# A change to a kernel

A Trainium2 kernel in raw Bass. Each change is traced through the code before it is run; then its result is given, and at the end why.

## The inputs

From the reference program:

~~~python
kernel_name = 'mk_xattn_ffn_d2_seqx_r4_72fc23'
~~~

The reference program's inputs, by name, type and shape:

~~~text
x: float32 [4, 512, 256]
ctx_1024: float32 [4, 512, 256]
L0_xattn_Wq: float32 [256, 256]
L0_xattn_bq: float32 [256]
L0_xattn_Wk: float32 [256, 256]
L0_xattn_bk: float32 [256]
L0_xattn_Wv: float32 [256, 256]
L0_xattn_bv: float32 [256]
L0_xattn_Wo: float32 [256, 256]
L0_xattn_bo: float32 [256]
L0_ffn_W_up: float32 [1024, 256]
L0_ffn_W_down: float32 [256, 1024]
L0_ffn_W_q: float32 [512, 256]
L0_ffn_keys: float32 [4, 64, 2, 64]
L0_ffn_down_embed: float32 [1024, 256]
L0_ffn_up_embed: float32 [1024, 256]
L1_xattn_Wq: float32 [256, 256]
L1_xattn_Wk: float32 [256, 256]
L1_xattn_Wv: float32 [256, 256]
L1_ffn_ln_gamma: float32 [256]
L1_ffn_ln_beta: float32 [256]
L1_ffn_gate_w: float32 [8, 256]
L1_ffn_w1: float32 [8, 512, 256]
L1_ffn_w2: float32 [8, 256, 512]
~~~

## The kernel

This version passes the check below. Parts that the changes do not touch are left out, as marked.

~~~python
from collections import Counter, namedtuple
from contextlib import ExitStack
import numpy as np
import concourse.bass as bass
from concourse import mybir
ALU = mybir.AluOpType
ACT = mybir.ActivationFunctionType
AX = mybir.AxisListType.X
F32 = mybir.dt.float32
F32R = mybir.dt.float32r
F16 = mybir.dt.float16
U32 = mybir.dt.uint32
P = 128
B, T, D = 4, 512, 256
TT, KC = T // P, D // P
H, DH = 16, 16
HG = 4
NG = H // HG
NU = NG * TT
# ... lines 20 to 27 left out
LASTU = B * NU
# ... lines 29 to 52 left out
XW = D + ME + 2
# ... lines 54 to 115 left out
BUSY = {LASTU + 5: 2, LASTU + 13: 3}
STEPS = (range(-HG, LASTU + 9), range(-HG, LASTU + 18))
# ... lines 118 to 121 left out
def attention_jobs():
    n, count, table, at, turn, last = 0, {"a": 0, "d": 0}, [], {}, Counter(), {}
    rounded = 0
    for L in range(2):
        steps = {}
        def add(U, kind, b, i, half=None):
# ... lines 128 to 131 left out
            if L == 0 and U != "first" and U > LASTU:
# ... lines 133 to 145 left out
        for U in STEPS[L]:
# ... lines 147 to 158 left out
            scores = [("s", n // (4 * NU), n % (4 * NU), None) for n in range(scored, min(scored + more, 4 * LASTU))]
# ... lines 160 to 162 left out
            if U >= 6 and U % 4 == 2 and U - 6 < LASTU:
# ... lines 164 to 172 left out
            if U % 4 == 1 and 1 < U < LASTU - 3:
# ... lines 174 to 200 left out
class Own:
    def __init__(self, eng, sem):
        self.eng, self.sem, self.k = eng, sem, 0
    def __call__(self, ins):
        ins.then_inc(self.sem, 1)
        self.k += 1
    def wait(self):
        self.eng.wait_ge(self.sem, self.k)
def build(nc, a, out):
    ctx = ExitStack()
    with ctx:
        sb = lambda name, shape, dt=F32: ctx.enter_context(nc.sbuf_tensor(name, shape, dt))
        sem = lambda name: ctx.enter_context(nc.semaphore(name))
# ... lines 214 to 216 left out
        wx = nc.dram_tensor("expert_weights_split", (ME, P, EW), F32, kind="Internal").ap()
        w_first = sb("w_first", [P, 4, KC, D])
        wo = w_first[:, 3]
        wq, wk, wv = [[w_first[:, i], sb(f"w{name}1", [P, KC, D])] for i, name in enumerate("qkv")]
        gw = sb("gw", [P, KC, ME + 1])
        gcol = sb("gcol", [P, 2 * KC])
        gbc = sb("gbc", [P, 2, ME])
        gwb = sb("gwb", [P, KC, ME])
        bqk = sb("bqk", [P, 2, KC])
        bvc = sb("bvc", [P, KC])
        bo_bc = sb("bo_bc", [P, D])
        last_up = sb("last_up", [P, D])
        ident = sb("ident", [P, P])
        ones = sb("ones", [P, P])
        near = sb("near", [P, P])
        before16 = sb("before16", [P, P], F16)
        ones16 = sb("ones16", [P, P], F16)
        tab = sb("tab", [P, NTAB])
        zero = sb("zero", [P, XW])
        x_tok = sb("x_tok", [P, B, TT, D])
        on = sb("on", [P, TT, D])
        oT = sb("oT", [P, T])
        negmax = sb("negmax", [P, 2, HG * TT])
        m_sb = sb("m_sb", [HG * TT, 2, P], F32R)
# ... lines 241 to 246 stand in the diff
        eps = sb("eps", [P, 1])
        scratch = sb("scratch", [P, 1])
        mv1 = sb("mv1", [P, NTL, 2])
        rstd1 = sb("rstd1", [P, NTL])
        mag = sb("mag", [P, RH])
        thr = sb("thr", [P, RING, RH])
        negm = sb("negm", [P, RING, RH])
        zz = sb("zz", [P, RH])
        rz = sb("rz", [P, RING, RH])
        hdc = sb("hdc", [P, RING])
        wc = sb("wc", [P, NTL])
        early = ctx.enter_context(ExitStack())
        eb = lambda name, shape, dt=F32: early.enter_context(nc.sbuf_tensor(name, shape, dt))
        sq = eb("sq", [P, NPAIR, T], F32R)
        sk = eb("sk", [P, NPAIR, T], F32R)
        pt = eb("pt", [P, 8, T])
        v_aug = eb("v_aug", [P, 2, TT, H, 32])
        hl = eb("hl", [P, 4, 2, T], F32R)
        ctxT = eb("ctxT", [P, 2, KC, T])
        xnT = eb("xnT", [P, KC, T])
        xn = eb("xn", [P, TT, D])
        wret = eb("wret", [P, 2, KC, RH * 2 * NK], F32R)
        moe_w = eb("moe_w", [P, 2, 2 * MC * D])
        sel = eb("sel", [2 * NK, 2 * NX * YK], F32R)
# ... lines 271 to 286 left out
        pay = sb("pay", [P, 2, TT, XW])
        xnT3 = sb("xnT3", [P, KC, T])
        mv3 = sb("mv3", [P, TT, 2])
        vv = sb("vv", [P, 2, TT])
        rs3 = sb("rs3", [P, 2, TT])
# ... lines 292 to 299 left out
        pick = sb("pick", [P, 2, TT, ME])
        pick16 = sb("pick16", [P, TT, ME], F16)
# ... lines 302 to 368 left out
        order4 = ring_order()
        pair_of = lambda item: ps[:, 2 + 2 * (pairs[item] % 2):4 + 2 * (pairs[item] % 2), :].rearrange("p a t -> p (a t)")
        s_x = [sem(f"x_in{b}") for b in range(B)]
        s_ctx = [sem(f"ctx_in{i}") for i in range(2)]
        s_wk = sem("key_weights_in"); s_wqk = sem("query_weights_in"); s_w = sem("weights_in"); s_late = sem("late_weights_in"); s_ci = sem("consts_in")
        s_selin = sem("selector_in"); s_sel = sem("selector_ready")
        s_conv = sem("consts_ready"); s_ms = sem("memsets_done"); s_fps = sem("first_pairs_psum"); s_fpl = sem("first_pairs_high"); s_fp = sem("first_pairs_stacked"); s_fb = sem("first_pairs_bias_in"); s_wf = sem("first_weights_arranged")
        s_wrl = sem("wret_split"); s_gi = sem("gate_weights_scaled"); s_wr = sem("ret_weights_in"); s_dk = sem("first_key_rows_written"); s_rows_in = sem("row_patterns_in"); s_crow = sem("const_rows_ready"); s_crowp = sem("const_rows_ready_later"); s_one = sem("one_row_ready"); s_rowin = sem("one_rows_in")
        s_bo_bc = sem("bo_ready"); s_va0 = sem("v_pads_ready")
        s_lnv = sem("ln_var"); s_lnd = sem("ln_sd"); s_rstd = sem("ln_rstd"); s_ln = sem("ln_out"); s_ln0 = sem("ln_out_first")
        s_job = sem("job_psum"); s_jd = sem("job_emptied_dve"); s_ja = sem("job_emptied_act")
        s_hi = sem("qk_high"); s_dw = sem("rows_written"); s_ld = [sem(f"stack_in{g}") for g in range(NG)]
        s_mr = [sem(f"max_rows_in{i}") for i in range(2)]
        s_st = sem("scoresT_psum"); s_e = sem("probs_ready")
        s_pv = sem("pv_psum"); s_near = sem("near_bias_applied"); s_nr = sem("near_bias_ready"); s_oT = sem("o_copied"); s_xb = sem("x_plus_bo"); s_res = sem("residual_added")
        s_n1 = sem("ln1_out"); s_wh = sem("weights_hi"); s_wl = sem("down_weights_split"); s_wl2 = sem("up_weights_split")
        s_front = sem("front_psum"); s_fe = sem("front_emptied"); s_xsl = sem("x_split")
        s_top = sem("top8_ready"); s_small = sem("top8_exp"); s_rz = sem("top8_sum"); s_cl = sem("clamped_pairs"); s_wc = sem("clamped_weight")
        s_tl = sem("sim_lo")
        s_S = sem("logit_psum"); s_pe = sem("p_exp"); s_pm = sem("p_masked")
        s_hd = sem("hd_psum"); s_u = sem("u_ready"); s_w4 = sem("expert_weights"); s_sum = sem("heads_added"); s_pown = sem("pool_own")
        s_f = sem("ff_psum"); s_fs = sem("ff_silu"); s_pre = sem("first_rows_low"); s_fd = sem("ff_down"); s_yu = sem("y_up"); s_x2 = sem("x2_ready")
        s_bh = sem("first_tiles_high"); s_v1 = sem("ln1_seed"); s_r1 = sem("ln1_rstd"); s_cn = sem("first_norm_out"); s_v2 = sem("ln2_seed"); s_r2 = sem("ln2_rstd")
        s_zero = sem("expert_rows_zeroed"); s_tab = sem("tables_in");
# ... lines 393 to 399 stand in the diff
        s_up = sem("up_psum"); s_gelu = sem("gelu_ready"); s_t2 = sem("gelu_turned")
        s_gh = sem("gelu_hi"); s_gl = sem("gelu_split"); s_dn = sem("down_psum")
        s_meta = sem("tile_rows_out"); s_y = sem("y_scaled"); s_yo = [sem(f"y_sent{i}") for i in range(3)]
        s_yin = [sem(f"y_in{i}") for i in range(4)]; s_fin = sem("out_ready")
        s_o = sem("out_stored")
        s_own = sem("dve_own")
        NQK, NW, NLATE, NCI = 2, 6, 9, 2
        x_split = lambda p: (s_jd, at[0, "nx", 0, p].done) if p < 2 else (s_xsl, p - 1)
        t_split = lambda n: (s_jd, at[0, "nt", 0, n].done) if n < 2 else (s_tl, n - 1)
        kcut = lambda w: w.rearrange("(k p) n -> p k n", p=P)
        rows_out = lambda n: 128 * n - 64
        tokens_of = lambda job: slice(0, T) if job.half is None else slice(T // 2 * job.half, T // 2 * (job.half + 1))
        tokens = lambda v: v.rearrange("(t p) d -> p t d", p=P)
        block = ctx.enter_context(nc.Block())
        @block.sync
        def _(sp):
            def load_ctx(L, b):
                if L == 0 and b >= 2:
                    sp.wait_ge(s_job, at[0, "v", b - 2, 1].n + 1)
                if L == 1 and b < 2:
                    sp.wait_ge(s_job, at[0, "v", b + 2, 1].n + 1)
                if L == 1 and b == 2:
                    sp.wait_ge(s_front, front["v", 0, 1] + 1)
                if L == 1 and b == 3:
# ... lines 424 to 436 left out
            def load_stacks(L, b, g):
                if b:
                    sp.wait_ge(s_st, 2 * (LASTU * L + NU * (b - 1) + 4 * g + 3) + 2)
# ... lines 440 to 447 left out
            def load_max(L, b, g):
                n = NG * (B * L + b) + g
# ... lines 450 to 453 left out
            def first_rows():
# ... lines 455 to 462 left out
                for g in range(NG):
# ... lines 464 to 469 left out
                for g in range(NG):
# ... lines 471 to 486 left out
            sp.dma_start(x_tok[:, 0], tokens(a["x"][0])).then_inc(s_x[0], 16)
# ... lines 488 to 495 left out
            for b in range(1, B):
                sp.dma_start(x_tok[:, b], tokens(a["x"][b])).then_inc(s_x[b], 16)
# ... lines 498 to 504 left out
            sp.wait_ge(s_dk, 64)
            sp.wait_ge(s_crowp, 2)
            for s in range(2):
                stack(0, 0, 1, s, sk)
            sp.wait_ge(s_dw, rows_out(1))
            for s in range(2):
                stack(0, 0, 1, s, sq)
            load_max(0, 0, 0)
            sp.wait_ge(s_crowp, 4)
            for g in range(2, NG):
                for s in range(2):
                    stack(0, 0, g, s, sk)
                    stack(0, 0, g, s, sq)
            sp.dma_start(st_sel, a["c_sel"]).then_inc(s_selin, 16)
            attention(0)
            load_ctx(1, 0)
            load_ctx(1, 1)
            xg_rows = xg.rearrange("(p k) w -> p k w", p=P)
            for i in range(4):
                n = XROWS // P
                k0, k1 = n * i // 4, n * (i + 1) // 4
                sp.dma_start(xg_rows[:, k0:k1, :], zero[:].unsqueeze(1).broadcast_to([P, k1 - k0, XW])).then_inc(s_zero, 16)
            first_rows()
            attention(1)
# ... lines 529 to 540 stand in the diff
                sp.dma_start(xr[:, j % 3, :], xg[bass.ds(row, P), :]).then_inc(s_xr[j % 3], 16)
            sp.wait_ge(s_dn, NTILE)
            for i in range(3):
                sp.wait_ge(s_yo[i], 16 * len(range(i, NTILE, 3)))
            for b in range(B):
                for i in range(2):
                    sp.dma_start(yfin[:, b, i], tokens(yg[NTOK * i + T * b:NTOK * i + T * (b + 1), :])).then_inc(s_yin[b], 16)
            for b in range(B):
                sp.wait_ge(s_fin, b + 1)
                sp.dma_start(tokens(out[b]), x_tok[:, b]).then_inc(s_o, 16)
            sp.wait_ge(s_o, 16 * B)
        @block.gpsimd
        def _(pool):
            fills = [(st_rows, 0.0), (eps[:], EPS), (ones[:], 1.0), (v_aug[:], 0.0), (v_aug[:, :, :, :, DH:DH + 1], 1.0),
                     (ones16[:], 1.0), (zero[:], 0.0), (gw[:, :, ME:ME + 1], 1.0 / D)]
            for i, (dst, value) in enumerate(fills):
                if i:
                    pool.wait_ge(s_ms, i)
                pool.memset(dst, value).then_inc(s_ms, 1)
            for dst, src in (
                (bo_bc[:], a["bo"].rearrange("(a n) -> a n", a=1).broadcast_to([P, D])), (bvc[:], a["bv"]),
                (gw[:, :, 0:ME], kcut(a["gate"])), (gcol[:, 0:KC], a["gamma"]),
                (gcol[:, KC:2 * KC], a["beta"]), (wo[:], kcut(a["wo0"])),
            ):
# ... lines 565 to 582 left out
            def norm(L, b, blocks=range(TT)):
# ... lines 584 to 589 left out
                for t in blocks:
                    pool.tensor_scalar(xn[:, t, :], x_tok[:, b, t, :], mv[:, b, t, 0:1], rstd[:, b, t:t + 1],
                                       ALU.subtract, ALU.mult).then_inc(s_ln, 1)
            def add_bo(b):
# ... lines 594 to 598 left out
                pool.tensor_tensor(x_tok[:, b], x_tok[:, b], bo_bc[:].unsqueeze(1).broadcast_to([P, TT, D]), ALU.add).then_inc(s_xb, 1)
# ... lines 600 to 658 left out
            for U in range(LASTU):
# ... lines 660 to 754 left out
            def ln3_newton(b):
                half = root[:, 0, 0:2 * TT]
                pool.wait_ge(s_seed, b + 1)
                for i in range(NEWTON):
                    own(pool.tensor_tensor(half, flat(rs3), flat(rs3), ALU.mult))
# ... lines 760 to 764 left out
                    own(pool.tensor_tensor(flat(rs3), flat(rs3), half, ALU.mult))
                    own.wait()
                pool.sem_inc(s_rs3, 1)
            def norm3(b):
                pool.wait_ge(s_rs3, b + 1)
                if b >= 2:
                    pool.wait_ge(s_sent[b % 2], 16 * 2 * TT)
                for t in range(TT):
                    pool.tensor_scalar(pay[:, b % 2, t, 0:D], x_tok[:, b, t, :], mv3[:, t, 0:1], rs3[:, 0, t:t + 1],
                                       ALU.subtract, ALU.mult).then_inc(s_ln3, 1)
            def send_rows(b, blocks):
                pool.wait_ge(s_ln3, TT * (b + 1))
                pool.wait_ge(s_rows, b + 1)
                pool.wait_ge(s_zero, 64)
                for t in blocks:
                    for s in range(2):
                        pool.indirect_dma_start(xg, bass.IndirectOffsetOnAxis(ap=rowi[:, b, s, t:t + 1], axis=0), pay[:, b % 2, t, :], None,
                                                bounds_check=XROWS - 1, oob_is_err=False).then_inc(s_sent[b % 2], 16)
            norm(1, 1)
            for U in STEPS[1]:
                if U >= 6 and U % 4 == 2 and U - 6 < LASTU - 4:
                    b, g = divmod((U - 6) // 4, NG)
                    cols = slice(64 * g, 64 * g + 64)
                    pool.wait_ge(s_jd, at[1, "ot", b, g].done)
                    pool.tensor_tensor(x_tok[:, b, :, cols], x_tok[:, b, :, cols], on[:, :, cols], ALU.add).then_inc(s_res, 1)
                if U == 2:
                    rstd2_newton(2, 4)
                if U in (7, 23):
                    norm(1, 2 + (U - 7) // NU)
                b, part = divmod(U - 21, NU)
                if 0 <= b < B - 1 and part == 0:
                    ln3_newton(b)
                    norm3(b)
                b, part = divmod(U - 33, NU)
# ... lines 799 to 805 stand in the diff
                        pool.wait_ge(s_rowin, 16 * 2)
                    load_expert((U - 11) // 8, (U - 11) // 2 % 4)
                if U in range(41, 57, 2):
                    if U == 41:
                        pool.wait_ge(s_job, at[1, "v", B - 1, 1].n + 1)
                        pool.wait_ge(s_dw, rows_out(2 * B))
                    load_expert(2 + (U - 41) // 8, (U - 41) // 2 % 4)
            for j in range(NTILE):
                if j == 0:
                    pool.wait_ge(s_tile, 1)
                pool.wait_ge(s_meta, j + 1)
                pool.wait_ge(s_y, j + 1)
                pool.indirect_dma_start(yg, bass.IndirectOffsetOnAxis(ap=dest[:, j:j + 1], axis=0), yo[:, j % 3, :], None,
                                        bounds_check=2 * NTOK - 1, oob_is_err=False).then_inc(s_yo[j % 3], 16)
        @block.scalar
        def _(act):
            for dst, src in ((wk[0][:], kcut(a["wk0"])), (bqk[:, 1, :], a["bk"])):
                act.dma_start(dst, src).then_inc(s_wk, 16)
            for dst, src in ((wq[0][:], kcut(a["wq0"])), (bqk[:, 0, :], a["bq"]), (wv[0][:], kcut(a["wv0"]))):
                act.dma_start(dst, src).then_inc(s_wqk, 16)
            def empty(L, job):
                act.wait_ge(s_job, job.n + 1)
                src = ps[:, job.bank, :]
                if job.kind == "xt":
# ... lines 830 to 855 left out
                if job.kind in "kq":
# ... lines 857 to 864 left out
                    if L == 0:
                        if job.kind == "q" and job.b == 0:
                            act.wait_ge(s_conv, 2)
                        act.activation(dst, src, ACT.Identity, bias=bqk[:, which, job.i:job.i + 1]).then_inc(s_hi, 1)
                    else:
                        act.activation(dst, src, ACT.Relu).then_inc(s_hi, 1)
            def attention(L):
                if L == 0:
                    first_pairs("k")
                for job in table[L]["first"]:
                    if job.kind == "k" and job.i == 0:
                        act.wait_ge(s_ci, 16 * NCI)
                        act.activation(near[:], st_dist, ACT.Exp, scale=-BIAS).then_inc(s_nr, 1)
# ... lines 878 to 880 left out
                for U in STEPS[L]:
                    Ug = LASTU * L + U
# ... lines 883 to 887 left out
                    if L == 0 and U == LASTU:
                        act.wait_ge(s_late, 16 * 8)
                        act.wait_ge(s_wxo[1], 16 * ME // 2)
                        act.copy(downs[0], wdown_e[:]).then_inc(s_wh, 1)
                    if U >= 5 and U % 4 == 1 and U - 5 < LASTU:
                        n = (Ug - 5) // 4
                        act.wait_ge(s_pv, 4 * n + 4)
                        if U > 5:
                            act.wait_ge(s_job, at[L, "ot", (U - 9) // NU, (U - 9) % NU // 4].n + 1)
                        act.copy(oT[:], ps[:, OBANK, :]).then_inc(s_oT, 1)
                    if L == 0 and U == LASTU + 1:
                        expand(0, 0)
                        expand(0, 1)
                        small_exp(0)
                        expand(0, 2)
                        expand(0, 3)
                    if L == 0 and U == 0:
                        act.wait_ge(s_nr, 1)
                        act.wait_ge(s_crowp, 4)
                    if L == 0 and U in (3, 4):
                        cols = slice(NX * YK * (U - 3), NX * YK * (U - 2))
                        act.wait_ge(s_selin, 16)
                        act.copy(sel[:, cols], st_sel[:, cols]).then_inc(s_sel, 1)
                    if L == 0 and U == 24:
                        act.copy(one_row[0:1, 0, :].rearrange("p (a t) -> p a t", t=P), ones[0:1, :].unsqueeze(1).broadcast_to([1, T // P, P])).then_inc(s_one, 1)
# ... lines 913 to 918 stand in the diff
                                act.wait_ge(s_pv, Ug - 1)
                            act.wait_ge(s_st, 2 * Ug + half + 1)
                            act.activation(pt[:, 4 * (U % 2) + 2 * half:4 * (U % 2) + 2 * half + 2, :],
                                           ps[:, 2 + 2 * half:4 + 2 * half, :], ACT.Exp, scale=(BIAS, SCALE)[L]).then_inc(s_e, 1)
                        if half == 0:
                            for job in table[L][U]:
                                if job.kind in ("xt", "k", "q", "v", "on", "gt", "wr", "gb", "nx", "nt"):
                                    empty(L, job)
            def first_pairs(kind):
                which = int(kind == "k")
                act.wait_ge(s_fb, 16 * 2)
                if kind == "q":
                    act.wait_ge(s_conv, 3)
                for e in range(2):
                    n = 2 * (1 - which) + e
                    act.wait_ge(s_fps, n + 1)
                    act.activation(first_high[:, n, :], ps[:, 2 + n, :], ACT.Identity, bias=bfirst[:, which, 1, e:e + 1],
                                   scale=low_rows[:, which:which + 1]).then_inc(s_fpl, 1)
            def first_query_rows(s):
                act.wait_ge(s_jd, at[0, "q", 0, s].done)
                dst = rows[0, 0, s].rearrange("l p t -> p l t")
                act.dma_start(dst[:, 0:2, :], hl[:, s].bitcast(F32)).then_inc(s_dw, 16)
                act.dma_start(dst[:, 2, :], hl[:, s, 0].bitcast(F32)).then_inc(s_dw, 16)
            act.wait_ge(s_ms, 2)
            act.wait_ge(s_lnv, 1)
            act.activation(sd[:], mv[:, 0, :, 1], ACT.Sqrt, bias=eps[:]).then_inc(s_lnd, 1)
# ... lines 945 to 964 left out
            def expand(n, h):
# ... lines 966 to 973 left out
                act.activation(weight(n, h), pair_of(("S", n, h)), ACT.Exp, bias=negm[:, n % RING, h:h + 1]).then_inc(s_pe, 1)
# ... lines 975 to 981 left out
            def weight_silu(n, h):
# ... lines 983 to 985 left out
                act.activation(weight(n, h), weight(n, h), ACT.Silu, scale=rz[:, n % RING, h:h + 1]).then_inc(s_w4, 1)
            def clamped_silu(n):
                act.wait_ge(s_cl, n + 1)
                flat = e64[:, n % RING].rearrange("p h i j -> p (h i j)")
                act.activation(flat, flat, ACT.Silu, scale=hdc[:, n % RING:n % RING + 1], accum_out=wc[:, n:n + 1]).then_inc(s_wc, 1)
# ... lines 991 to 1064 left out
            def scale(j):
# ... lines 1066 to 1069 left out
                act.activation(yo[:, j % 3, :], ps[:, 6 + j % 2, 0:D], ACT.Copy, scale=wsel[:, j:j + 1]).then_inc(s_y, 1)
            act.wait_ge(s_tile, 1)
            tile_hi(0)
            for j in range(NTILE):
# ... lines 1074 to 1076 left out
                if j >= 1:
                    scale(j - 1)
                gelu_hi(j)
            scale(NTILE - 1)
        @block.tensor
        def _(pe):
# ... lines 1083 to 1093 left out
            def extra(L, job, part):
# ... lines 1095 to 1098 left out
                if job.kind in ("xt", "on", "gt") and part == 0:
                    src = {"xt": xn, "on": on, "gt": x_tok[:, b]}[job.kind]
                    if job.kind == "on":
                        pe.wait_ge(s_jd, at[L, "ot", b, NG - 1].done)
                    for t in range(TT):
                        if job.kind == "xt" and i == 0:
                            pe.wait_ge(s_ln if b else s_ln0, TT * ((B - 1) * L + b - 1 if b else L) + t + 1)
                        if job.kind == "gt" and i == 0 and t == 0:
                            pe.wait_ge(s_res, NG * (b + 1))
# ... lines 1108 to 1149 left out
                if job.kind == "rk" and part == 0:
                    pe.wait_ge(s_pick, b + 1)
                    for t in range(TT + 1):
                        for u in range(min(t + 1, TT)):
                            ins = pe.matmul(dst[:, t * ME:(t + 1) * ME], (before16 if u == t else ones16)[:], pick16[:, u, :],
# ... lines 1155 to 1187 left out
            def scores_by_key(L, U, half):
                b, u = divmod(U, NU)
                g, c = divmod(u, TT)
                n = NG * (B * L + b) + g
                if c == 0 and half == 0:
                    pe.wait_ge(s_mr[n % 2], 32 * (n // 2 + 1))
                if U:
                    pe.wait_ge(s_e, 2 * (LASTU * L + U - 1) + half + 1)
# ... lines 1196 to 1200 left out
            def values(L, U):
                b, u = divmod(U, NU)
                g, c = divmod(u, TT)
                Ug = LASTU * L + U
# ... lines 1205 to 1218 left out
            def turn_out(L, job):
                bank_free(job)
                pe.wait_ge(s_oT, NG * (B * L + job.b) + job.i + 1)
# ... lines 1222 to 1224 left out
            def keep_busy(count):
                for i in range(count):
                    pe.matmul(ps[:, 5, :].rearrange("p (a t) -> p a t", t=P), ones[:], ones[:].unsqueeze(1).broadcast_to([P, 512 // P, P]), start=True, stop=True)
            def turn_max(L, job):
                bank_free(job)
                pe.wait_ge(s_jd, at[L, "s", job.b, 16 * job.i + 15].done)
                n = NG * (B * L + job.b) + job.i
# ... lines 1232 to 1238 left out
            def attention(L):
                if L == 0:
                    pe.wait_ge(s_ms, 3)
                    keep_busy(6)
# ... lines 1243 to 1262 left out
                for U in STEPS[L]:
# ... lines 1264 to 1266 left out
                    if L and U in BUSY:
                        keep_busy(BUSY[U])
                    if L == 0 and U == LASTU + 1:
                        pe.wait_ge(s_e, 2 * LASTU)
# ... lines 1271 to 1273 left out
                    if L == 0 and U == LASTU + 4:
                        for bank in (0, 1):
                            emptied_by(max(job for job in at.values() if job.n < at[0, "ot", B - 1, NG - 1].n and job.bank == bank))
# ... lines 1277 to 1286 left out
                    keys = 0 <= U < LASTU
# ... lines 1288 to 1307 left out
                    if 1 <= U <= LASTU:
# ... lines 1309 to 1464 left out
                    similarity(s + 2)
                if s == 15:
                    first_values(1)
                if y >= 0:
                    add_experts(y, range(3, 6))
                if s:
                    logits(s, 3)
                if s % 2 and (s + 3) // 2 < NTL // 2:
                    turn_norm((s + 3) // 2)
                if s in (13, 14):
                    first_projection("k", s - 13)
                if s == 15:
                    first_xt(0)
                if y >= 0:
                    add_experts(y, range(6, EC))
                if s == 15:
                    first_xt(1)
                if s:
                    ff_up(s - 1)
                if 2 <= s + 1 < NTL:
                    turn_sim(s + 1)
                if s == 15:
                    first_projection("q", 0)
                    first_projection("q", 1)
# ... lines 1489 to 1495 stand in the diff
                    pe.wait_ge(s_xl, j - 1)
                for k in range(KC):
                    ins = pe.transpose(ps[:, j % 2, k * P:(k + 1) * P], xr[:, j % 3, k * P:(k + 1) * P], ident[:])
                ins.then_inc(s_t1, 1)
            def up(j, w):
                if j < ME:
                    pe.wait_ge(s_wx[j], 16 if j >= 4 else 64)
                pe.wait_ge(s_xl, j + 1)
                if j >= 2:
                    pe.wait_ge(s_gelu, j - 1)
                for k in range(KC):
                    ins = products(ps[:, 2 + j % 2, :], lambda i: xhl[:, j % 2, i, k * P:(k + 1) * P],
                                   lambda i: wexp[:, bass.ds(w + (i * KC + k) * MF, MF)], k == 0, k == KC - 1)
                ins.then_inc(s_up, 1)
            def turn_gelu(j):
                pe.wait_ge(s_gelu, j + 1)
                if j >= 2:
                    pe.wait_ge(s_gl, j - 1)
                for f in range(MC):
                    ins = pe.transpose(ps[:, 4 + j % 2, f * P:(f + 1) * P], gg[:, j % 2, f * P:(f + 1) * P], ident[:])
                ins.then_inc(s_t2, 1)
            def down(j, w):
                pe.wait_ge(s_gl, j + 1)
                if j >= 2:
# ... lines 1520 to 1539 left out
        def _(dve):
# ... lines 1541 to 1544 left out
            def stats(slots, src, blocks):
                for t in blocks:
                    own(dve.bn_stats(st6[:, slots + t, :], src[:, t, :]))
            def moments(slots, into):
                own.wait()
                for t in range(TT):
                    own(dve.bn_aggr(into[:, t, :], st6[:, slots + t, :]))
                own.wait()
# ... lines 1553 to 1569 left out
            def empty(L, job):
# ... lines 1571 to 1573 left out
                if job.kind == "s":
                    v, r = divmod(i, 4)
                    n = NG * (B * L + b) + v // 4
# ... lines 1577 to 1594 left out
                if job.kind == "m":
                    n = NG * (B * L + b) + i
# ... lines 1597 to 1599 left out
                if job.kind == "ot":
                    o4 = src.rearrange("p (t j c) -> p t j c", t=TT, j=HG)
                    if b or i:
                        dve.wait_ge(s_jd, at[L, "ot", (NG * b + i - 1) // NG, (i - 1) % NG].done)
                    own(dve.reciprocal(rec[:], o4[:, :, :, DH]))
                    own.wait()
                    if L == 1 and b:
                        dve.wait_ge(s_res, NG * (b - 1) + i + 1)
                    dve.tensor_tensor(on[:, :, 64 * i:64 * (i + 1)].rearrange("p t (j c) -> p t j c", c=DH), o4[:, :, :, 0:DH],
                                      rec[:].unsqueeze(3).broadcast_to([P, TT, HG, DH]), ALU.mult).then_inc(s_jd, 1)
                    if (L, b, i) == (1, B - 1, NG - 1):
                        cols = slice(64 * i, 64 * i + 64)
                        dve.wait_ge(s_jd, job.done)
                        dve.tensor_tensor(x_tok[:, b, :, cols], x_tok[:, b, :, cols], on[:, :, cols], ALU.add).then_inc(s_res, 1)
# ... lines 1614 to 1617 left out
                if job.kind == "wo":
                    if i == 0:
                        dve.wait_ge(s_xb, b + 1)
                    dst = x_tok[:, b, 2 * i:2 * i + 2, :].rearrange("p t d -> p (t d)")[:, tokens_of(job)]
                    dve.tensor_tensor(dst, src[:, tokens_of(job)], dst, ALU.add).then_inc(s_jd, 1)
            def attention(L):
# ... lines 1624 to 1632 left out
                for U in STEPS[L]:
# ... lines 1634 to 1647 left out
                    if L == 0 and 0 <= b < 3 and part in (0, 1):
                        if part == 0:
                            dve.wait_ge(s_jd, at[0, "wo", b, 1].done)
                        stats(TT * b, x_tok[:, b], range(2 * part, 2 * part + 2))
                        if part:
                            moments(TT * b, mv1[:, TT * b:TT * (b + 1)])
                    if L == 0 and U == 50:
                        own_wait(root_seed(rstd1[:, 0:TT], mv1[:, 0:TT, 1], root[:, 0, 0:TT]))
                    if L == 0 and 51 <= U < 51 + NEWTON:
                        own_wait(root_round(rstd1[:, 0:TT]))
                    if L == 0 and U in (54, 57):
                        norm1_first((U - 54) // 3)
                    if L == 0 and U in (59, 61):
                        top8((U - 59) // 2)
                    if L == 0 and U == LASTU:
                        root_seed(rstd1[:, TT:3 * TT], mv1[:, TT:3 * TT, 1], root[:, 0, 0:2 * TT]).then_inc(s_v1, 1)
                    if L == 0 and U == LASTU + 1:
                        dve.wait_ge(s_wh, 1)
                        dve.tensor_tensor(downs[1], wdown_e[:], downs[0].bitcast(F32), ALU.subtract).then_inc(s_wl, 1)
                    if L == 0 and U == LASTU + 4:
                        mask(0, 0)
                        mask(0, 1)
                        times_hidden(0, 0)
                        mask(0, 2)
                        times_hidden(0, 1)
                        norms8(0)
# ... lines 1674 to 1684 stand in the diff
                            ln3_root(b)
                        if part == 9:
                            gate_top(b)
                        if part == 10:
# ... lines 1689 to 1695 stand in the diff
            def first_pairs(kind):
                which = int(kind == "k")
                dve.wait_ge(s_fb, 16 * 2)
                dve.wait_ge(s_crow, 2 - which)
                if kind == "q":
                    dve.wait_ge(s_conv, 3)
                for e in range(2):
                    n = 2 * (1 - which) + e
                    dve.wait_ge(s_fpl, n + 1)
                    for s in range(2):
                        r = slice(HALF * s, HALF * s + BROW)
                        dve.scalar_tensor_tensor(out=(sk if which else sq)[r, e, :], in0=ps[r, 2 + n, :], scalar=bfirst[r, which, 0, e:e + 1],
                                                 in1=first_high[r, n, :].bitcast(F32), op0=ALU.add, op1=ALU.subtract).then_inc(s_fp, 1)
            def norm1_first(p):
                dve.wait_ge(s_job, at[0, "xt", B - 1, 1].n + 1)
                dve.wait_ge(s_jd, at[0, "wo", 0, 1].done)
                for t in range(2 * p, 2 * p + 2):
                    dve.tensor_scalar(xnb_first[p][:, t % 2, :], x_tok[:, 0, t, :], mv1[:, t, 0:1], rstd1[:, t:t + 1], ALU.subtract, ALU.mult).then_inc(s_n1, 1)
            def top8(n):
                r = n % RING
                if n >= 2:
                    dve.wait_ge(s_cl, n - 1)
                dve.wait_ge(*(s_jd, at[0, "ns", 0, n].done) if n < 2 else (s_fe, front["sim", n, 0] + 1))
                sim = simcat[n % 2].rearrange("p (h s k) -> p h s k", h=RH, s=2)
# ... lines 1720 to 1731 left out
                own(dve.tensor_scalar(ixg[:, r], ix8[:], float(NX), None, ALU.is_ge))
                both = sxy[:, r].rearrange("p h s j -> p (h s) j")
                own(dve.tensor_tensor(ex[:, r, 0:2 * RH, :], both, both[:, :, 0:1].broadcast_to([P, 2 * RH, 8]), ALU.subtract))
                own.wait()
                chosen = s64[:, n % 2].rearrange("p h i j -> p h (i j)")
                own(dve.tensor_tensor(chosen, chosen, v8[:, r, :, 7:8].broadcast_to([P, RH, 64]), ALU.is_ge))
                own(dve.scalar_tensor_tensor(out=thr[:, r], in0=mag[:], scalar=-DELTA, in1=v8[:, r, :, 7], op0=ALU.mult, op1=ALU.add))
                own(dve.tensor_scalar(negm[:, r], v8[:, r, :, 0], -1.0, None, ALU.mult))
                own(dve.tensor_tensor(ex[:, r, 2 * RH:3 * RH, :], v8[:, r], v8[:, r, :, 0:1].broadcast_to([P, RH, 8]), ALU.subtract))
                own.wait()
                dve.sem_inc(s_top, 1)
            def first_weights(which):
                w = (wq, wk)[which][0]
                for k in range(KC):
                    for e in range(2):
                        own(dve.tensor_copy(wfirst[:, which, k, e, :].rearrange("p (s i c) -> p s i c", s=2, i=4),
                                            w[:, k, :].rearrange("p (s c e) -> p s c e", s=2, e=NPAIR)[:, :, :, e].unsqueeze(2).broadcast_to([P, 2, 4, DH])))
                own.wait()
            def batch_stats(b):
                dve.wait_ge(s_x[b], 16)
                stats(TT * b, x_tok[:, b], range(TT))
                moments(TT * b, mv[:, b])
            def first_norm():
                dve.wait_ge(s_rstd, 1)
# ... lines 1756 to 1765 stand in the diff
                own_wait(dve.reciprocal(gz3[:], gz3[:]))
                own_wait(dve.tensor_tensor(vv[:, 1, :], mv3[:, :, 1], gz3[:], ALU.mult))
                if b < B - 1:
                    root_seed(flat(rs3), flat(vv), flat(vv)).then_inc(s_seed, 1)
                else:
                    inverse_root(flat(rs3), flat(vv)).then_inc(s_rs3, 1)
            per_e = lambda v: v.unsqueeze(1).broadcast_to([P, TT, ME])
            per_t = lambda v: v.unsqueeze(2).broadcast_to([P, TT, ME])
            def gate_logits(job, src):
                src = src[:, 0:TT * (ME + 1)].rearrange("p (t e) -> p t e", e=ME + 1)
                dve.wait_ge(s_rs3, job.b + 1)
                own(dve.tensor_tensor(gz3[:], rs3[:, 0, :], rs3[:, 1, :], ALU.mult))
                own_wait(dve.tensor_tensor(lg2[:], src[:, :, ME:ME + 1].broadcast_to([P, TT, ME]), per_e(gbc[:, 0, :]), ALU.mult))
                dve.tensor_tensor(lg[:], src[:, :, 0:ME], lg2[:], ALU.subtract).then_inc(s_jd, 1)
                dve.wait_ge(s_jd, job.done)
                own_wait(dve.tensor_tensor(lg[:], lg[:], per_t(gz3[:]), ALU.mult))
                own(dve.tensor_tensor(lg[:], lg[:], per_e(gbc[:, 1, :]), ALU.add))
            def gate_top(b):
                own.wait()
                for t in range(TT):
                    own(dve.max(mx8[:, t, :], lg[:, t, :]))
                own.wait()
                dve.tensor_tensor(lg2[:], lg[:], mx8[:, :, 0:1].broadcast_to([P, TT, ME]), ALU.subtract).then_inc(s_gm, 1)
            def gate_index(b):
                for t in range(TT):
                    own(dve.max_index(mi8[:, t, :], mx8[:, t, :], lg[:, t, :]))
                own.wait()
                own(dve.tensor_copy(two_e[:], mi8[:, :, 0:2].rearrange("p t i -> p i t")))
            def gate_pick(b):
# ... lines 1795 to 1806 stand in the diff
                own(dve.reciprocal(gz[:], gz[:]))
                dve.wait_ge(s_pick, b + 1)
                own_wait(dve.tensor_tensor(ee[:], ee[:], pick16[:], ALU.mult))
                own(dve.tensor_tensor(pay[:, b % 2, :, D:D + ME], ee[:], per_t(gz[:]), ALU.mult))
            def place_tokens(job, src):
                b = job.b
                src = src[:, 0:(TT + 1) * ME].rearrange("p (t e) -> p t e", e=ME)
                count = col("base") if b == 0 else base[:]
                own_wait(dve.tensor_tensor(place[:], src[:, 0:TT], count.unsqueeze(1).broadcast_to([P, TT, ME]), ALU.add))
                dve.tensor_tensor(base[:], src[:, TT], count, ALU.add).then_inc(s_jd, 1)
            def place_rows(b):
                own_wait(dve.tensor_tensor(pick_row[:], pick[:], place[:].unsqueeze(1).broadcast_to([P, 2, TT, ME]), ALU.mult))
                own_wait(dve.tensor_reduce(rowf[:], pick_row[:], AX, ALU.add))
                own_wait(dve.tensor_copy(rowi[:, b], rowf[:]))
                dve.sem_inc(s_rows, 1)
            def tile_tables():
                per_tile = lambda v, n: v.unsqueeze(1).broadcast_to([P, NTILE, n])
                per_e = lambda v, n: v.unsqueeze(2).broadcast_to([P, NTILE, n])
                dve.wait_ge(s_jd, at[1, "rk", B - 1, 0].done)
                own_wait(dve.tensor_tensor(cnt[:], base[:], col("base"), ALU.subtract))
                own_wait(dve.tensor_scalar(cnti[:], cnt[:], float(P - 1), None, ALU.add))
                own_wait(dve.tensor_scalar(cnti[:], cnti[:], 7, None, ALU.logical_shift_right))
                own_wait(dve.tensor_copy(tiles[:], cnti[:]))
                own_wait(dve.tensor_scalar(tiles[:], tiles[:], 1.0, None, ALU.max))
# ... lines 1831 to 1848 left out
            stats(0, x_tok[:, 0], range(TT))
            moments(0, mv[:, 0])
# ... lines 1851 to 1864 left out
            def norm1(p):
# ... lines 1866 to 1868 left out
                for i in range(2):
                    n = 2 * p + i
                    dve.tensor_scalar(xnb[:, i, :], x_tok[:, n // TT, n % TT, :], mv1[:, n, 0:1], rstd1[:, n:n + 1], ALU.subtract, ALU.mult).then_inc(s_n1, 1)
# ... lines 1872 to 1900 left out
            def pair_sum(p):
                b, t = 2 * p // TT, 2 * p % TT
                dst = x_tok[:, b, t:t + 2, :].rearrange("p t d -> p (t d)")
# ... lines 1904 to 1908 left out
            def pair_rest(p):
# ... lines 1910 to 1912 left out
                for i in range(2):
                    own(dve.scalar_tensor_tensor(out=x_tok[:, b, t + i, :], in0=last_up[:], scalar=wc[:, 2 * p + i:2 * p + i + 1], in1=x_tok[:, b, t + i, :],
                                                 op0=ALU.mult, op1=ALU.add))
                own.wait()
                for i in range(2):
                    own(dve.bn_stats(st6[:, 2 * p + i, :], x_tok[:, b, t + i, :]))
                own.wait()
                for i in range(2):
                    own(dve.bn_aggr(mv[:, b, t + i, :], st6[:, 2 * p + i, :]))
# ... lines 1922 to 1934 left out
            def first_cx(i):
                dve.wait_ge(s_front, front[("cx", 0, 0) if i else ("xt", NTL // 2 - 1, 0)] + 1)
                for t in range(2 * i, 2 * i + 2):
                    dve.tensor_scalar(xnb[:, t % 2, :], x_tok[:, 0, t, :], mv[:, 0, t, 0:1], rstd[:, 0, t:t + 1], ALU.subtract, ALU.mult).then_inc(s_cn, 1)
            for s in range(NTL):
# ... lines 1940 to 1943 left out
                if s == 3:
                    dve.wait_ge(s_r1, 1)
                    stats(3 * TT, x_tok[:, 3], range(TT))
                    moments(3 * TT, mv1[:, 3 * TT:NTL])
# ... lines 1948 to 2002 left out
            for b in range(B):
                dve.wait_ge(s_yin[b], 32)
                own_wait(dve.tensor_tensor(x_tok[:, b], x_tok[:, b], yfin[:, b, 0], ALU.add))
                dve.tensor_tensor(x_tok[:, b], x_tok[:, b], yfin[:, b, 1], ALU.add).then_inc(s_fin, 1)
# ... lines 2007 to 2044 left out
~~~

## The check

Each version is built for the chip and then run in the instruction-level simulator with its race detector on. The run must end, and the outputs must be finite and agree with the reference within bounds. A version can fail by a data race, a semaphore race, a deadlock, NaN or inf, wrong values, a read of memory that it has not written, or a refusal by the build. The simulator fills memory that was never written with NaN and refuses most reads of bytes that still belong to an earlier tile.

## Change 1, to the kernel above

~~~diff
--- before.py
+++ after.py
@@ -241,6 +241,8 @@
         rec = sb("rec", [P, TT, HG])
         st6 = sb("st6", [P, B * TT, 6])
         mv = sb("mv", [P, B, TT, 2])
+        last6 = sb("last6", [P, TT, 2, 6])
+        nb3 = sb("nb3", [P, TT])
         rstd = sb("rstd", [P, B, TT])
         sd = sb("sd", [P, TT])
         root = sb("root", [P, 2, NTL])
@@ -393,7 +395,7 @@
         s_raw = [sem(f"raw_weights_in{i}") for i in range(2)]
         s_wsp = sem("expert_weights_split"); s_wxo = [sem(f"expert_weights_out{i}") for i in range(2)]; s_wx = [sem(f"expert_in{e}") for e in range(ME)]
         s_seed = sem("ln3_seed"); s_rs3 = sem("ln3_rstd"); s_ln3 = sem("ln3_out")
-        s_gm = sem("gate_shifted"); s_ge = sem("gate_exp"); s_pick = sem("experts_picked")
+        s_gm = sem("gate_shifted"); s_ge = sem("gate_exp"); s_pick = sem("experts_picked"); s_nb = sem("last_norm_bias")
         s_row = sem("sim_rows_ready"); s_rows = sem("expert_rows_known"); s_sent = [sem(f"rows_sent{i}") for i in range(2)]
         s_tile = sem("tile_tables"); s_xr = [sem(f"tile_in{i}") for i in range(3)]
         s_t1 = sem("tile_turned"); s_xh = sem("tile_hi"); s_xl = sem("tile_split")
@@ -529,12 +531,15 @@
             sp.wait_ge(s_st, 4 * LASTU)
             sp.wait_ge(s_pv, 2 * LASTU)
             for e in range(4, ME):
+                if e == 6:
+                    sp.wait_ge(s_rows, B)
                 sp.dma_start(wexp[:, (ME - 1 - e) * EW:(ME - e) * EW].bitcast(F32), wx[e]).then_inc(s_wx[e], 16)
             sp.wait_ge(s_tile, 1)
-            for i in range(2):
-                sp.wait_ge(s_sent[i], 16 * 2 * TT * 2)
             for j in range(NTILE):
                 row = sp.value_load(tile_row[0:1, j:j + 1], min_val=0, max_val=XROWS - P)
+                if j == 0:
+                    for i in range(2):
+                        sp.wait_ge(s_sent[i], 16 * 2 * TT * 2)
                 if j >= 3:
                     sp.wait_ge(s_t1, j - 2)
                     sp.wait_ge(s_meta, j - 2)
@@ -799,7 +804,6 @@
                 if 0 <= b < B - 1 and part < TT:
                     send_rows(b, (part,))
                 if b == B - 1:
-                    norm3(b)
                     send_rows(b, range(TT))
                 if U in range(11, 27, 2):
                     if U == 11:
@@ -913,6 +917,12 @@
                     if L == 1 and U >= 30 and U % NU == 14 and U < 30 + LASTU:
                         act.wait_ge(s_gm, (U - 30) // NU + 1)
                         act.activation(ee[:], lg2[:], ACT.Exp).then_inc(s_ge, 1)
+                    if L == 1 and U == LASTU + 14:
+                        act.wait_ge(s_nb, 1)
+                        act.wait_ge(s_sent[(B - 1) % 2], 16 * 2 * TT)
+                        for t in range(TT):
+                            act.activation(pay[:, (B - 1) % 2, t, 0:D], x_tok[:, B - 1, t, :], ACT.Identity,
+                                           bias=nb3[:, t:t + 1], scale=rs3[:, 0, t:t + 1]).then_inc(s_ln3, 1)
                     for half in range(2):
                         if 0 <= U < LASTU:
                             if half == 0 and U >= 2:
@@ -1489,7 +1499,10 @@
             ff_up(NTL - 1)
             finish_tile(NTL - 3)
             attention(1)
-            keep_busy(14)
+            keep_busy(12)
+            for i in range(2):
+                pe.wait_ge(s_sent[i], 16 * 2 * TT * 2)
+            keep_busy(2)
             def turn_tile(j):
                 pe.wait_ge(s_xr[j % 3], 16 * (j // 3 + 1))
                 if j >= 2:
@@ -1674,11 +1687,17 @@
                         mask(0, 3)
                         times_hidden(0, 2)
                         times_hidden(0, 3)
+                    if L == 1 and U == LASTU:
+                        dve.wait_ge(s_res, NG * B - 1)
+                        stats_of(0, 64 * (NG - 1), 0, range(TT))
                     b, part = divmod(U - 19, NU)
                     if L == 1 and 0 <= b < B:
                         if part in (0, 1):
                             dve.wait_ge(s_res, NG * (b + 1))
-                            stats(0, x_tok[:, b], range(2 * part, 2 * part + 2))
+                            if b < B - 1:
+                                stats(0, x_tok[:, b], range(2 * part, 2 * part + 2))
+                            else:
+                                stats_of(64 * (NG - 1), D, 1, range(2 * part, 2 * part + 2))
                         if part == 1:
                             ln3_variance(b)
                         if part == 2:
@@ -1689,7 +1708,7 @@
                             gate_index(b)
                         if part == 11:
                             gate_pick(b)
-                        if part == 12:
+                        if part == (11 if b == B - 1 else 12):
                             gate_weights(b)
                         if part == 13:
                             place_rows(b)
@@ -1756,10 +1775,19 @@
                 for t in range(TT):
                     dve.tensor_scalar(xn[:, t, :], x_tok[:, 0, t, :], mv[:, 0, t, 0:1], rstd[:, 0, t:t + 1],
                                       ALU.subtract, ALU.mult).then_inc(s_ln0, 1)
+            def stats_of(c0, c1, piece, blocks):
+                for t in blocks:
+                    own(dve.bn_stats(last6[:, t, piece, :], x_tok[:, B - 1, t, c0:c1]))
             def ln3_variance(b):
                 if b:
                     dve.wait_ge(s_ln3, TT * b)
-                moments(0, mv3)
+                if b < B - 1:
+                    moments(0, mv3)
+                else:
+                    own.wait()
+                    for t in range(TT):
+                        own(dve.bn_aggr(mv3[:, t, :], last6[:, t].rearrange("p i s -> p (i s)")))
+                    own.wait()
                 own(dve.tensor_copy(vv[:, 0, :], mv3[:, :, 1]))
                 own_wait(dve.tensor_scalar(gz3[:], mv3[:, :, 1], EPS, None, ALU.add))
             def ln3_root(b):
@@ -1795,12 +1823,14 @@
                 own.wait()
                 for i in range(2):
                     own(dve.tensor_tensor(pick[:, i], per_e(col("expert")), per_t(two_e[:, i, :]), ALU.is_equal))
+                own.wait()
+                dve.tensor_tensor(pick16[:], pick[:, 0], pick[:, 1], ALU.add).then_inc(s_pick, 1)
+                if b == B - 1:
+                    dve.scalar_tensor_tensor(out=nb3[:], in0=mv3[:, :, 0], scalar=-1.0, in1=rs3[:, 0, :], op0=ALU.mult, op1=ALU.mult).then_inc(s_nb, 1)
                 if b >= 2:
                     dve.wait_ge(s_sent[b % 2], 16 * 2 * TT)
                 own(dve.tensor_copy(pay[:, b % 2, :, D + ME + 1], two_e[:, 0, :]))
                 own(dve.tensor_copy(pay[:, b % 2, :, D + ME], col("token")[:, TT * b:TT * (b + 1)]))
-                own.wait()
-                dve.tensor_tensor(pick16[:], pick[:, 0], pick[:, 1], ALU.add).then_inc(s_pick, 1)
             def gate_weights(b):
                 dve.wait_ge(s_ge, b + 1)
                 own_wait(dve.tensor_reduce(gz[:], ee[:], AX, ALU.add))
~~~

### Trace

1. Hunks in order.
- SBUF: `last6` [P,4,2,6] (192 B a partition) and `nb3` [P,4] (16 B).
- Semaphore `s_nb`.
- SP: a wait `s_rows >= B` before expert 6; the `s_sent` waits move behind the first `value_load`.
- Pool: `norm3(b)` for b = 3 goes; `send_rows` stays.
- ACT: at U = 78 four Identity activations write `pay[:, 1, t, 0:D]` and increment `s_ln3`.
- PE: `keep_busy(14)` becomes 12, two `s_sent` waits, then 2, all on bank 5.
- DVE: batch 3 statistics in two pieces into `last6`; `gate_weights(3)` at part 11; `stats_of`; the aggregate; `s_pick` raised earlier; `nb3` computed.

2. Numbers: NU = 16, LASTU = 64, and `STEPS[1]` runs -4..81. The two SBUF tensors' sizes sum to 208 B a partition; the total cannot be formed from the printed lines. One more semaphore joins a list well short of the 256 on the core, of which some are reserved (Trainium Kernel Development and Optimization).

3. Is the early piece read before x is final? DVE at U = 64 executes `dve.wait_ge(s_res, NG * B - 1)`, which is 15. Pool increments at U = 6, 10, ..., 62, since `U - 6 < LASTU - 4`: 15 increments, the last for b = 3, g = 2. The sixteenth comes from DVE in `empty` of "ot" (3,3). That job stands in DVE's own step 66, behind this wait, so its increment cannot stand in for a pool one in this wait. Columns 0..191 are therefore complete, and the later add touches only 192..255.

4. Can that wait hang? Pool's step 62 needs `at[1, "ot", 3, 2].done`. Its oT copy is at ACT U = 61, and the "ot" job condition in the table is `U % 4 == 2`, so U = 62. The table's body is left out, but DVE's order then has it before 64. Pool's earlier waits include `send_rows(1)` at 49..52 on `s_rows` 2 (DVE, U = 48) and `ln3_newton(2)` at 53 on `s_seed` 3 (DVE, part 2 of b = 2, near 53). Pool's `send_rows(2)` starts only at 65, after `place_rows(2)` at DVE U = 64. None needs DVE beyond 64.

5. Second piece: for b = 3, part 0 is U = 67 and part 1 is U = 68. Each waits `s_res >= 16` and reads columns 192..255 for t = 0,1 and then 2,3. All eight [P,6] records are written through `own`, and `own.wait()` precedes `bn_aggr` over [P,12]. Does the aggregate weight 192 against 64 properly? The Trainium skill does not say what the six values are. Six per record, aggregated from one record into mean and variance, fits count-carrying partial statistics; two unequal records then combine by count. This is a small numeric uncertainty, with no line against it.

6. Name scope: `stats_of` is defined after `attention` in the DVE function, but the U = 64 call happens inside `attention(1)`, run later. `last6` is used only for b = 3, and `st6` slots 0..3 still serve the other batches.

7. `mv3` and `rs3` for b = 3: `ln3_variance(3)` waits `s_ln3 >= 12`, meaning pool's `norm3(2)` has finished its reads. `ln3_root` finishes with `inverse_root(...).then_inc(s_rs3, 1)`, and DVE itself waits `s_rs3 >= 4` in `gate_logits`. So `nb3`, in `gate_pick` at U = 78, has a same-engine read ordered by a semaphore. The Trainium skill's VectorE page warns that DVE's drain alone does not make such reads safe; here the wait does. The value is (mean * -1) * rs, as x*rs + nb requires. `in0` and `in1` are SBUF tensors over all partitions, so they start in the same quadrant.

8. ACT at U = 78 waits `s_nb >= 1` and `s_sent[1] >= 128`. `s_nb` follows DVE's waits on `s_rs3`, on `s_res` 15 and 16, and on its own statistics, so x, `rs3` and `nb3` are ordered for ACT. `pay[:, 1]` was last read by batch 1's eight scatter DMAs, 8 * 16 = 128: covered. Batch 3's increments to the same semaphore need `s_ln3 >= 16`, hence ACT past its wait, and `s_rows >= 4`, hence DVE past its own wait in `gate_pick`. No increment can mix in. Scale and bias are [P,1] SBUF operands, which ScalarE accepts.

9. Does `s_ln3` now have a mixed count? Pool supplies 1..12 and ACT 13..16. ACT starts only after DVE saw 12, so the waits at 4, 8 and 12 cannot be met by ACT. `send_rows(3)` runs once, since divmod(81 - 33, 16) = (3, 0), and waits for all 16.

10. Waits lost with pool's `norm3(3)`: `s_rs3 >= 4` and `s_sent[1] >= 128`. Both are reached transitively through `s_ln3 >= 16`.

11. Cycle between ACT and DVE at U = 78? ACT first does the exp, waiting `s_gm >= 4` from `gate_top(3)` at U = 76, and only then waits `s_nb`. DVE in `gate_pick(3)` raises `s_pick`, then `s_nb`, then waits `s_sent[1]`; `gate_weights(3)` next waits `s_ge >= 4`, raised by the exp ahead of ACT's new wait. No circle there. ACT's jobs of step 78 come after its new wait. Could DVE need one before `gate_pick`? The gate logits are already used at 76, and "rk" of batch 3 needs `s_pick`. The table is left out; nothing printed shows such a need.

12. `gate_pick` reordered: the new `own.wait()` follows the two `pick` writes, so `pick16` reads finished data. The `pay` metadata copies stay pending under `own`; are they finished before the scatter? `place_rows` calls `own_wait`, which waits for the whole count, before `dve.sem_inc(s_rows, 1)`. `send_rows` waits `s_rows >= b + 1`. The same closes the gate weights written at part 11. `pick16` overwrite: PE's previous "rk" reads were finished before `place_tokens` of that batch.

13. `ee` for b = 3: ACT's write follows `s_gm` 4, issued by DVE long after `gate_weights(2)` at U = 63, whose results later own waits cover.

14. SP: the wait `s_rows >= 4` is met by DVE at U = 80. Experts 6 and 7 are first needed by PE's `up` after attention, so DVE does not depend on them. `value_load` of `tile_row` still follows `s_tile`; the `xg` DMA still follows both `s_sent` totals of 2 batches * 8 * 16 = 256.

15. PE: waiting for 256 on both after `attention(1)` needs only pool, ACT and DVE work whose PE inputs have been issued. `send_rows(3)` precedes pool's `s_tile` wait, so there is no cycle. The two late matmuls write bank 5. ACT's last score read there was U = 63, and the next user is `turn_gelu(1)` on PE itself. No printed access to bank 5 by an engine other than PE sits between.

16. Weighing: no fault found. The riskiest new access is ACT's write of `pay[:, 1]` from x, `rs3` and `nb3`, closed by the `s_nb` and `s_sent[1]` waits and passed on by `s_ln3`. The residual doubts are the unequal-piece aggregate and the hidden job table. The forecast is a pass.

Verdict before the run: it passes the check (chance of passing: 86 in 100).

### Result

The version passed the check. It also gave the right result on a Trainium2 chip.

## Why change 1 passed

A near version deadlocked:

~~~text
DeadlockException: Deadlock detected!
simulate(): machine quiescent with 20 timeline(s) still parked — deadlock:
  Core 0: PL is stuck at I-2162 (EventSemaphore, just before kernel.py:786): ln3_out (Sem205) is 12 and must be >= 16. Everything found on this core that adds to it has run; PL I-2115 (TensorScalarPtr, kernel.py:778) is the last in program order.
  Core 0: ACT is
~~~

From that version to this one:

~~~diff
--- before.py
+++ after.py
@@ -918,5 +918,5 @@
                         act.wait_ge(s_gm, (U - 30) // NU + 1)
                         act.activation(ee[:], lg2[:], ACT.Exp).then_inc(s_ge, 1)
-                    if L == 1 and U == 30 + LASTU - 2:
+                    if L == 1 and U == LASTU + 14:
                         act.wait_ge(s_nb, 1)
                         act.wait_ge(s_sent[(B - 1) % 2], 16 * 2 * TT)
~~~

The move of the last normalisation from Pool to ACT could most easily have broken at the supply of `s_ln3`. Pool's `norm3` now gives 4 increments for each of three batches, 12 in all, while `send_rows(3)` still waits for `TT * (b + 1)`, which is 16. The last four come only from the ACT block, and it runs only if its step occurs in the loop.

`STEPS[1]` is `range(-HG, LASTU + 18)`, so U runs from -4 to 81. `U == LASTU + 14` is 78 and is reached. There `s_nb` is raised by DVE in `gate_pick(3)`, also at its step 78, and the exp that `gate_weights(3)` needs stands ahead of ACT's new waits, so no circle forms.

The near version tests `U == 30 + LASTU - 2`, which is 92, beyond the last step. ACT never emits the four activations. Its message matches: `ln3_out` "is 12 and must be >= 16", with a Pool TensorScalarPtr the last adder in program order.

The deciding rule comes from the code: the trip range and the increments it yields must meet the wait. The message confirms the count. The pass on the chip was reported for this version only.

The trace in hindsight. Steps 2, 8 and 9 decided it: the range -4..81, the block at 78, and 12 plus 4 increments for the wait of 16. Step 11 closed the ACT and DVE circle. The range and the 78 were never set side by side in one line, though that is where the near version fails.

Step 2's "well short of the 256" was not counted: `ln3_out` is Sem205 and 33 more follow it in the list, so the last is likely 238. Step 5's unequal pieces were left open; the pass, on the chip too, settles that they combine correctly. Steps 4, 11 and 12 lean partly on the left-out job table or helpers, and step 14's "Experts 6 and 7" assumes an unprinted `ME`.

To carry over. When part of a semaphore's increments moves to another engine under a test such as `U == ...`, check that the value lies inside that engine's loop range, then add up the increments of all engines against the final wait.
